# A change to a kernel

A Trainium2 kernel in Tile. Each change is traced through the code before it is run; then its result is given, and at the end why.

## The reference

~~~python
import numpy as np
import jax
import jax.numpy as jnp
def _softmax(x, axis=-1):
    return jax.nn.softmax(x, axis=axis)
def _gelu(x):
    return jax.nn.gelu(x, approximate=True)
def _silu(x):
    return jax.nn.silu(x)
def _sigmoid(x):
    return jax.nn.sigmoid(x)
def _layernorm(x, axis=-1, eps=1e-05):
    m = jnp.mean(x, axis=axis, keepdims=True)
    v = jnp.var(x, axis=axis, keepdims=True)
    return (x - m) / jnp.sqrt(v + eps)
def _scatter_add(tgt, idx, src, axis=0):
    return tgt.at[idx].add(src)
def _segment_sum(src, seg, n):
    return jax.ops.segment_sum(src, seg, n)
kernel_name = 'mk_gnn_resnorm_d1_gnn_r8_3df9fb'
def setup_inputs(seed: int=0):
    np.random.seed(seed)
    _w = jnp.asarray
    def _rec_inputs():
        import jax
        import jax.numpy as jnp
        _gk = jax.random.key(seed)
        x = -0.0006008 + 1.001 * jax.random.normal(jax.random.fold_in(_gk, 1), (6250, 128), jnp.float32)
        src = jax.random.randint(jax.random.fold_in(_gk, 2), (100000,), 0, 6250, jnp.int32)
        dst = jax.random.randint(jax.random.fold_in(_gk, 3), (100000,), 0, 6250, jnp.int32)
        _o = jnp.argsort(dst, stable=True)
        src = src[_o]
        dst = dst[_o]
        edge_attr_128 = 0.000167468 + 1.0002 * jax.random.normal(jax.random.fold_in(_gk, 11), (100000, 128), jnp.float32)
        return (x, src, dst, edge_attr_128)
    x, src, dst, edge_attr_128 = _rec_inputs()
    def _L0_gnn_setup():
        import jax, jax.numpy as jnp
        import numpy as np
        N_NODES = 2500
        N_EDGES = 40000
        D = 128
        LN_EPS = 1e-05
        key = jax.random.key(seed)
        k1, k2, k3, k4 = jax.random.split(key, 4)
        x = jax.random.normal(k1, (N_NODES, D), dtype=jnp.float32)
        edge_index = jax.random.randint(k2, (2, N_EDGES), 0, N_NODES, dtype=jnp.int64)
        edge_attr = jax.random.normal(k3, (N_EDGES, D), dtype=jnp.float32)
        W = jax.random.normal(k4, (3 * D, D), dtype=jnp.float32) / np.sqrt(3 * D)
        b = jnp.zeros((D,), dtype=jnp.float32)
        gamma = jnp.ones((D,), dtype=jnp.float32)
        beta = jnp.zeros((D,), dtype=jnp.float32)
        return {'x': x, 'edge_index': edge_index, 'edge_attr': edge_attr, 'W': W, 'b': b, 'gamma': gamma, 'beta': beta}
    _L0_gnn_all = _L0_gnn_setup()
    _L0_gnn_in = {k: v for k, v in _L0_gnn_all.items() if k in ('W', 'b', 'gamma', 'beta')}
    del _L0_gnn_all
    return {'x': x, 'src': src, 'dst': dst, 'edge_attr_128': edge_attr_128, 'L0_gnn_W': _L0_gnn_in['W'], 'L0_gnn_b': _L0_gnn_in['b'], 'L0_gnn_gamma': _L0_gnn_in['gamma'], 'L0_gnn_beta': _L0_gnn_in['beta']}
def reference(x, src, dst, edge_attr_128, L0_gnn_W, L0_gnn_b, L0_gnn_gamma, L0_gnn_beta):
    import jax
    import jax.numpy as jnp
    def _L0_gnn_ref(x, edge_index, edge_attr, W, b, gamma, beta):
        import jax, jax.numpy as jnp
        import numpy as np
        N_NODES = 2500
        N_EDGES = 40000
        D = 128
        LN_EPS = 1e-05
        row, col = (edge_index[0], edge_index[1])
        msg_in = jnp.concatenate([x[row], x[col], edge_attr], axis=-1)
        h = msg_in @ W + b
        mu = jnp.mean(h, axis=-1, keepdims=True)
        var = jnp.mean(jnp.square(h - mu), axis=-1, keepdims=True)
        h = (h - mu) * jax.lax.rsqrt(var + LN_EPS) * gamma + beta
        msg = jax.nn.relu(h)
        out = jax.ops.segment_sum(msg, row, num_segments=x.shape[0])
        return out
    edge_index = jnp.stack([src, dst])
    x = _layernorm(x + _L0_gnn_ref(x, edge_index, edge_attr_128, L0_gnn_W, L0_gnn_b, L0_gnn_gamma, L0_gnn_beta), axis=-1)
    return x
_drawn_inputs = setup_inputs
def setup_inputs(seed=0):
    import zlib
    import numpy as np
    out = dict(_drawn_inputs(seed))
    spreads = {'L0_gnn_b': (0.0, 0.1), 'L0_gnn_gamma': (1.0, 0.2), 'L0_gnn_beta': (0.0, 0.1)}
    factors = {}
    for name, (base, spread) in spreads.items():
        noise = np.random.default_rng([zlib.crc32(name.encode()), seed]).standard_normal(out[name].shape)
        drawn = base * np.exp(spread * noise) if base else spread * noise
        out[name] = jnp.asarray(drawn.astype(out[name].dtype))
    for name, factor in factors.items():
        out[name] = (out[name] * factor).astype(out[name].dtype)
    return out
~~~

## The kernel

This version passes the check below. Parts that the changes do not touch are left out, as marked.

~~~python
from contextlib import ExitStack
import concourse.bass as bass
import concourse.tile as tile
from concourse import mybir
from concourse._compat import with_exitstack
from concourse.masks import make_identity
F32 = mybir.dt.float32
BF16 = mybir.dt.bfloat16
F16 = mybir.dt.float16
I32 = mybir.dt.int32
AF = mybir.ActivationFunctionType
ALU = mybir.AluOpType
AX = mybir.AxisListType
P = 128
D = 128
# ... lines 16 to 18 left out
TILES = 782
LAST = E - (TILES - 1) * P
NB, BN = 50, 125
RUN = 8
NPAD = 6400
PT = 4
WN = 42
TABLES = [(0, 512), (0, 1536), (0, NPAD)]
PIECES = 196
# ... lines 28 to 43 stand in the diff
ROW = 132
ACW = 130
MAGIC = 12582912.0
BIG = 1.0e4
def first_tiles():
    out = [0]
    for n, _, _, _ in SPLITS:
# ... lines 51 to 56 stand in the diff
    return t.unsqueeze(2).to_broadcast([t.shape[0], t.shape[1], n])
def row_bc(t, n):
    return t.unsqueeze(1).to_broadcast([t.shape[0], n, t.shape[1]])
def flat(t):
    return t.rearrange("p t d -> p (t d)")
def fast_path(ctx, tc, io, bad_d):
    nc = tc.nc
    first_tile = first_tiles()
    const = ctx.enter_context(tc.tile_pool(name="const", bufs=1))
    dram = ctx.enter_context(tc.tile_pool(name="dram", bufs=1, space=bass.MemoryType.DRAM))
# ... lines 67 to 74 stand in the diff
    early = ExitStack()
    setup = early.enter_context(tc.tile_pool(name="setup", bufs=1))
    proj_pool = early.enter_context(tc.tile_pool(name="proj", bufs=2))
    xT_of = {}
    def load_x(g, k):
        xT = proj_pool.tile([P, XG * P], F32, name="xT", bufs=3)
        n = min(XG * P, (NPAD, TABLES[1][1])[k] - g * XG * P)
        nc.sync.dma_start(xT[:, :n], io[("xT", "xN")[k]][:, g * XG * P:g * XG * P + n])
        xT_of[g, k] = xT
    n0 = SPLITS[0][3][0]
# ... lines 85 to 92 left out
    eps = const.tile([P, 1], F32, name="eps")
# ... lines 94 to 116 left out
    ident = const.tile([P, P], F32, name="ident")
# ... lines 118 to 125 left out
    iota_p, zero_p, at = beside[:, 0:P], beside[:, P:P + 1], beside[:, P + 8:P + 8 + NB]
    part = const.tile([P, 1], F32, name="part")
    before = const.tile([P, P], BF16, name="before")
    ident_h = const.tile([P, P], BF16, name="ident_h")
# ... lines 130 to 133 left out
    def constants():
# ... lines 135 to 138 left out
        nc.vector.tensor_scalar(before, iota_row, part, None, op0=ALU.is_gt)
        nc.vector.tensor_copy(spare, spare_i)
        nc.vector.tensor_scalar(over_w[:, 0:1], part, WN - 0.5, float(WN), op0=ALU.is_gt,
                                op1=ALU.mult)
        nc.vector.tensor_scalar(over_w[:, 1:2], part, 2 * WN - 0.5, float(WN), op0=ALU.is_gt,
                                op1=ALU.mult)
        nc.vector.tensor_tensor(part_w, part, over_w[:, 0:1], op=ALU.subtract)
        nc.vector.tensor_tensor(part_w, part_w, over_w[:, 1:2], op=ALU.subtract)
        nc.vector.tensor_copy(ident_h, ident)
        nc.vector.tensor_copy(ident_f16, ident)
# ... lines 149 to 161 stand in the diff
    w = const.tile([P, 3, D], F32, name="w")
    bias = const.tile([P, D], F32, name="bias")
    def signs():
        nc.vector.tensor_scalar(sgn, gamma_bc, 0.0, 2.0, op0=ALU.is_ge, op1=ALU.mult)
        nc.vector.tensor_scalar(sgn, sgn, -1.0, None, op0=ALU.add)
    def weights(j0, j1):
        nc.vector.tensor_reduce(wsum[:, j0:j1], w3[:, j0:j1, :], axis=AX.X, op=ALU.add)
        nc.vector.tensor_scalar(wmean[:, j0:j1], wsum[:, j0:j1], 1.0 / D, None, op0=ALU.mult)
        for j in range(j0, j1):
# ... lines 171 to 177 left out
    bkt = const.tile([P, TILES], F32, name="bkt")
    bkt_h = const.tile([P, TILES], BF16, name="bkt_h")
    sloc = const.tile([P, TILES], F32, name="sloc")
    src_f = setup.tile([P, TILES], F32, name="src_f")
    def source_blocks(t0, t1):
        c = slice(t0, t1)
        nc.vector.tensor_copy(src_f[:, c], src_i[:, c])
        nc.vector.tensor_scalar(sloc[:, c], src_f[:, c], 0.5, 1.0 / NB, op0=ALU.add, op1=ALU.mult)
        nc.vector.tensor_scalar(sloc[:, c], sloc[:, c], -0.5, MAGIC, op0=ALU.add, op1=ALU.add)
        nc.vector.tensor_scalar(sloc[:, c], sloc[:, c], -MAGIC, None, op0=ALU.add)
        nc.vector.scalar_tensor_tensor(bkt[:, c], sloc[:, c], -float(NB), src_f[:, c],
                                       op0=ALU.mult, op1=ALU.add)
        nc.vector.tensor_copy(bkt_h[:, c], bkt[:, c])
# ... lines 191 to 202 stand in the diff
    bad = const.tile([P, 5], F32, name="bad")
    nc.vector.memset(bad, 0.0)
    ones_f = const.tile([P, 1], F32, name="ones_f")
    nc.vector.memset(ones_f, 1.0)
    dst_f = setup.tile([HALF, 2, PT * P], F32, name="dst_f")
    drel = setup.tile([HALF, 2, PT * P], BF16, name="drel")
    def windows(k):
        if k == 0:
            nc.vector.tensor_copy(flat(dst_f), flat(dst_i))
# ... lines 212 to 245 left out
    acc = tabs.tile([P, NB, ACW], F32, name="acc")
    n_proj = [-(-NB // XG), TABLES[1][1] // (XG * P)]
    n_banks = 0
    def project(g, k):
        nonlocal n_banks
        t0 = g * XG
# ... lines 252 to 260 left out
        full = ps[:, :m, :]
        if k == 0:
            o = [xa[:, t0:t0 + m, i * D:(i + 1) * D] for i in range(3)]
            full_t = proj_pool.tile([P, XG, D], F32, name="full", bufs=2)
            full = full_t[:, :m, :]
# ... lines 266 to 272 left out
        rest_t = proj_pool.tile([P, XG, D], F32, name="rest", bufs=2)
        rest = rest_t[:, :m, :]
        nc.vector.tensor_tensor(rest, full, o[0], op=ALU.subtract)
# ... lines 276 to 280 left out
        if k == 1:
            n0 = g * XG * P
            for (lo, hi), t in zip(TABLES[:2], xb_d):
                if lo <= n0 < hi:
                    nc.sync.dma_start(
                        dram_ap(t, (n0 - lo) * D, [[XG * D, P], [(hi - lo) * D, 3], [1, XG * D]]),
                        xb_t.rearrange("p i t d -> p i (t d)"))
        if k == 2:
            nc.sync.dma_start(
                dram_ap(xb_d[2], t0 * D, [[NB * D, P], [NPAD * D, 3], [1, m * D]]),
                xb_t[:, :, :m, :].rearrange("p i t d -> p i (t d)"))
        yield
    room = [const.tile([P, NB], F32, name=f"room{s}") for s in range(len(SPLITS))]
    place_i = const.tile([P, TILES], I32, name="place_i")
# ... lines 295 to 301 stand in the diff
        oh_v, sc_v, far_v = [
            bass.AP(tensor=t.tensor, offset=t.offset, ap=[list(t.ap[0]), [T, NB], [1, T]])
            for t in (oh, sc, far)]
        early = t0 < SPLITS[0][3][0] + SPLITS[0][3][1]
        parts = [(0, NB)] if early else [(0, NB // 2), (NB // 2, NB)]
        for b0, b1 in parts:
            nc.vector.tensor_tensor(oh_v[:, b0:b1, :], row_bc(bkt_h[:, t0:t0 + T], b1 - b0),
                                    col_bc(iota_p[:, b0:b1], T), op=ALU.is_equal)
            yield
        for b0, b1 in parts:
# ... lines 312 to 316 left out
        end = place_pool.tile([P, NB + 1], F32, name="end")
        nc.vector.memset(end[:, 0:1], 0.0)
        nc.vector.tensor_copy(end[:, 1:], sc_v[:, :, T - 1])
        cnt = place_pool.tile([P, NB], BF16, name="cnt")
        nc.vector.tensor_tensor(cnt, end[:, 1:], end[:, :NB], op=ALU.subtract)
        yield
        ps = counts
# ... lines 324 to 329 stand in the diff
        for b0, b1 in parts:
            nc.vector.tensor_tensor(far_v[:, b0:b1, :], oh_v[:, b0:b1, :],
                                    col_bc(at[:, b0:b1], T), op=ALU.mult)
            yield
        nc.vector.tensor_tensor(sc_v, sc_v, oh_v, op=ALU.mult)
        pos_t = place_pool.tile([P, TMAX], F32, name="pos")
        pos = pos_t[:, :T]
        if t0 == 0:
# ... lines 338 to 340 left out
        else:
            yield
            sums = counts
# ... lines 344 to 350 left out
            nc.vector.tensor_reduce(pos, sums[:, :PG * T].rearrange("p (g t) -> p t g", g=PG),
                                    axis=AX.X, op=ALU.add)
        place = place_pool.tile([P, TMAX], F32, name="place")
        nc.vector.scalar_tensor_tensor(place[:, :T], pos, 2.0, bkt[:, t0:t0 + T],
                                       op0=ALU.mult, op1=ALU.add)
        over = place_pool.tile([P, TMAX], F32, name="over")
# ... lines 357 to 363 stand in the diff
        yield
    def check_early():
        n = place_pool.tile([P, NB], F32, name="n_edges")
# ... lines 367 to 382 stand in the diff
        nc.vector.tensor_reduce(bad_n, counts[0:1, 0:5].unsqueeze(1), axis=AX.X, op=ALU.add)
        nc.vector.tensor_copy(bad_d, bad_n)
    HS, DG = 8, 2
    hs_all = [const.tile([P, PT, ROW], F32, name=f"hs{i}") for i in range(HS)]
    for h in hs_all:
        nc.gpsimd.memset(h[:, :, D:ROW], 0.0)
    held = {}
    def edge_loads(q, queue=None):
        if q % DG or q >= PIECES:
            return
        t0 = q * PT
        g = min(DG, PIECES - q)
        eT = edge.tile([P, DG * PT * P], F32, name="eT", bufs=3)
        db = edge.tile([P, DG * PT * P], BF16, name="db", bufs=3)
# ... lines 397 to 416 left out
    def edge_hot(q):
# ... lines 418 to 421 left out
        db = held[q // DG][1][:, c0:c0 + m * P]
        if q < BY_PE:
            db = psum.tile([P, PT * P], F32, name="sel", bufs=BANKS["sel"])
# ... lines 425 to 428 left out
    def edges(s, q):
        t0 = q * PT
        m = min(PT, TILES - t0)
        c0 = q % DG * PT * P
        eT = held[q // DG][0][:, c0:c0 + m * P]
        oh, win = held.pop(("oh", q)), held.pop(("win", q))
        hp = psum.tile([P, PT, P], F32, name="hp", bufs=2)
        for j in range(m):
            at = slice(j * P, (j + 1) * P)
            nc.tensor.matmul(hp[:, j, :], eT[:, at], w[:, 2, :], start=j == 0, stop=False,
                             skip_group_check=True)
        for j in range(m):
            at = slice(j * P, (j + 1) * P)
            nc.tensor.matmul(hp[:, j, :], oh[:3 * WN, at], win[:3 * WN, :],
                             start=False, stop=j == m - 1, skip_group_check=True)
        held["hp", q] = hp
    def scatters(s, q):
        t0 = q * PT
        m = min(PT, TILES - t0)
        hs, hp = hs_all[q % HS], held.pop(("hp", q))
        evict = nc.scalar.copy(hs[:, :m, 0:D], hp[:, :m, :])
        nc.scalar.copy(hs[:, :m, D], sloc[:, t0:t0 + m])
        for j in range(m):
# ... lines 452 to 476 stand in the diff
    beta2 = const.tile([P, D], F32, name="beta2")
    def cuts():
        t = beta2
        nc.vector.tensor_tensor(g2, gamma_bc, sgn, op=ALU.mult)
        nc.vector.tensor_scalar(t, g2, 1.0e-30, None, op0=ALU.max)
        nc.vector.reciprocal(t, t)
        nc.vector.tensor_tensor(t, t, beta_bc, op=ALU.mult)
        nc.vector.tensor_scalar(t, t, -1.0, BIG, op0=ALU.mult, op1=ALU.min)
        nc.vector.tensor_scalar(cut, t, -BIG, None, op0=ALU.max)
# ... lines 486 to 550 stand in the diff
            self.std[g] = std
        def root(self, g):
            m = self.groups[g][1]
            self.rstd[g] = late["blk"].tile([P, PT], F32, name="rstd", bufs=4)
            nc.vector.reciprocal(self.rstd[g][:, :m], self.std[g][:, :m])
# ... lines 556 to 593 stand in the diff
                                               accum_out=total[:, j:j + 1])
# ... lines 595 to 628 stand in the diff
        for _ in range(n):
            next(g, None)
    n_step = 8
    pieces = []
    for s in range(n_split):
        t = first_tile[s]
        for T in SPLITS[s][3]:
            pieces.append((t / PT, places(s, t, T), T, s))
# ... lines 637 to 645 left out
    groups = [project(0, 1)]
# ... lines 647 to 672 left out
    todo = [(g, 1) for g in range(1, n_proj[1])]
    todo += [(g, k) for g in range(n_proj[0]) for k in (2, 0)]
    loads = {2 * g + n_proj[1] - 4: (g, 0) for g in range(1, n_proj[0])}
    n_todo = len(todo)
    others = {1: lambda: bases(range(1, len(TABLES))),
# ... lines 678 to 681 left out
    steps_at = {}
    free = 9
    for n, (want, g, T, s) in enumerate(pieces):
# ... lines 685 to 688 left out
        elif n == 2:
# ... lines 690 to 693 left out
        assert at_slots[-1] < want
        for x in at_slots:
            steps_at.setdefault(x, []).append(g)
# ... lines 697 to 748 stand in the diff
            while ahead <= min(q + 4, 3 + q + q // 3):
# ... lines 750 to 760 stand in the diff
                run(g)
            work(n - 1)
            if s == 0:
                if todo and q % 4 != 3:
                    groups = groups[-5:] + [project(*todo.pop(0))]
# ... lines 766 to 805 stand in the diff
            f[i - 3].stats()
        if at(i - 4):
            f[i - 4].norm()
        if at(i - 3):
            f[i - 3].middle()
        if at(i):
            x[i].root(0)
# ... lines 813 to 834 stand in the diff
@with_exitstack
def gnn_resnorm_kernel(ctx, tc, io):
    nc = tc.nc
    keep = ctx.enter_context(tc.tile_pool(name="keep", bufs=1))
    bad_t = keep.tile([1, 1], I32, name="bad_t")
    with ExitStack() as inner:
        fast_path(inner, tc, io, bad_t)
# ... lines 842 to 847 left out
G_GROUP = 4
G_NODES = 8
def general_path(ctx, tc, io):
# ... lines 851 to 854 left out
    const = ctx.enter_context(tc.tile_pool(name="g_const", bufs=1))
    dram = ctx.enter_context(tc.tile_pool(name="g_dram", bufs=1, space=bass.MemoryType.DRAM))
    psum = ctx.enter_context(tc.tile_pool(name="g_psum", bufs=2, space=bass.MemoryType.PSUM))
# ... lines 858 to 860 left out
    groups = [(b0, min(G_NODES, NB - b0)) for b0 in range(0, NB, G_NODES)]
# ... lines 862 to 865 left out
    ident = const.tile([P, P], F32, name="g_ident")
# ... lines 867 to 876 left out
    eps = const.tile([P, 1], F32, name="g_eps")
# ... lines 878 to 880 left out
    before = const.tile([P, P], F32, name="g_before")
    nc.vector.tensor_scalar(before, kmm, 0.0, None, op0=ALU.is_ge)
# ... lines 883 to 886 left out
    with tc.tile_pool(name="g_node", bufs=2) as node:
# ... lines 888 to 891 left out
        for b0, n in groups:
# ... lines 893 to 909 left out
        parts = P if n else E - e0
# ... lines 911 to 914 left out
    with tc.tile_pool(name="g_load", bufs=2) as load, tc.tile_pool(name="g_work", bufs=2) as work:
        for e0, parts, n in chunks:
# ... lines 917 to 931 left out
            for j0 in range(0, n, G_GROUP):
# ... lines 933 to 962 left out
                eT = work.tile([P, G_GROUP, P], F32, name="g_eT")
# ... lines 964 to 1005 left out
    with tc.tile_pool(name="g_fin", bufs=2) as fin:
        for b0, n in groups:
# ... lines 1008 to 1039 left out
    xblk = xp.reshape(P, NB * D)
    xT = xp.reshape(P, NB, D).transpose(2, 1, 0).reshape(D, NB * P)
    n_all = TABLES[1][1]
# ... lines 1043 to 1046 left out
    eT = np.pad(ea, ((0, pad), (0, 0))).T
# ... lines 1048 to 1056 left out
    io = {k[3:]: nc.dram_tensor(k, v.shape, mybir.dt.from_np(v.dtype), kind="ExternalInput").ap()
          for k, v in arrays.items()}
# ... lines 1059 to 1063 left out
~~~

## The check

Each version is built for the chip and then run in the instruction-level simulator with its race detector on. The run must end, and the outputs must be finite and agree with the reference within bounds. A version can fail by a data race, a semaphore race, a deadlock, NaN or inf, wrong values, a read of memory that it has not written, or a refusal by the build. The simulator fills memory that was never written with NaN and refuses most reads of bytes that still belong to an earlier tile. Tile gives a tile its slot at its first write; tiles of one tag take their slots in the order in which the code first writes them, while other ready work may be reordered; a deadlock over slots is found when the kernel is built. The race detector takes semaphore waits and drains, with what follows from them, as order. Queue order serves between TensorE's matmuls and transposes, except in the row-tile case below; on another engine it does not order a compute instruction's write after an earlier compute instruction's read, whatever the distance. It also counts as data races, when nothing orders them, two engines on one PSUM bank and 32-partition quadrant, reads included; two matmuls from different row tiles of one tiling mode into one bank and quadrant; and two Pool instructions in which different Q7 cores both read or both write the same 16 partitions, the cores being counted from each operand's start partition. A wait on an engine's compute instruction covers its earlier compute instructions. Most reads of SBUF or PSUM bytes last written under another tensor's name are refused, padding included.

## Change 1, to the kernel above

~~~diff
--- before.py
+++ after.py
@@ -28,16 +28,20 @@
 TABLE_FROM = [0, 13, 45, PIECES]
 HALF = PIECES // 2
 BANKS = {"hp": 2, "sel": 3, "tr": 1}
-SPLITS = [(164, 4, 320, [12, 24, 43, 43, 42]),
-          (168, 4, 320, [42, 42, 42, 42]),
-          (168, 4, 320, [42, 42, 42, 42]),
-          (164, 4, 320, [41, 41, 41, 41]),
-          (118, 3, 192, [40, 39, 39])]
+SPLITS = [(188, 4, 384, [12, 24, 38, 38, 38, 38]),
+          (192, 4, 384, [39, 39, 38, 38, 38]),
+          (140, 3, 256, [35, 35, 35, 35]),
+          (96, 2, 176, [32, 32, 32]),
+          (48, 1, 72, [24, 24]),
+          (44, 1, 64, [22, 22]),
+          (40, 1, 56, [40]),
+          (34, 1, 44, [34])]
+FREE = 2
 EARLY = 19
 TMAX = 43
 BY_PE = 2
-FN = 2
-BY_DVE = [(0,), (0,), (0,), (0,), ()]
+UB = 4
+RING = 40
 PG = 7
 PG_AT = 192
 XG = 4
@@ -51,6 +55,13 @@
         out.append(out[-1] + n)
     assert out[-1] == TILES
     return out
+def first_rows():
+    out = [0]
+    for _, k, _, _ in SPLITS:
+        out.append(out[-1] + k * P)
+    return out
+ROWS = first_rows()
+CAP = ROWS[-1]
 def dram_ap(t, offset, ap):
     return bass.AP(tensor=t.tensor, offset=t.offset + offset, ap=ap)
 def col_bc(t, n):
@@ -67,8 +78,7 @@
     psum = ctx.enter_context(tc.tile_pool(name="psum", bufs=1, space=bass.MemoryType.PSUM))
     xb_d = [dram.tile([3, hi - lo, D], BF16, name=f"xb_d{k}") for k, (lo, hi) in enumerate(TABLES)]
     drel_d = dram.tile([PIECES, PT * P], BF16, name="drel_d")
-    sorted_d = [dram.tile([NB * k * P + n * P, ROW], F32, name=f"sorted{s}")
-                for s, (n, k, _, _) in enumerate(SPLITS)]
+    sorted_d = dram.tile([NB * CAP + TILES * P, ROW], F32, name="sorted")
     tabs = ctx.enter_context(tc.tile_pool(name="tabs", bufs=1))
     place_pool = ctx.enter_context(tc.tile_pool(name="place", bufs=1))
     edge = ctx.enter_context(tc.tile_pool(name="edge", bufs=2))
@@ -149,13 +159,22 @@
     empty = const.tile([P, RUN, ROW], F32, name="empty")
     nc.gpsimd.memset(empty, 0.0)
     nc.gpsimd.memset(empty[:, :, D:D + 1], 200.0)
-    def clear(s, p0, n, queue):
+    written = mybir.DependencyInfo(mybir.DependencyClass.Sync, mybir.DependencyReason.DATA)
+    def behind(i, earlier):
+        tc.add_manual_dep(i.ins, earlier.name, written, reason="rows of the sorted table")
+    clears, last_scatters = {}, {s: [] for s in range(len(SPLITS))}
+    def clear(s, p0, queue):
         _, k, f, _ = SPLITS[s]
         parts = 2 * (k * P - f) // RUN
-        return queue.dma_start(
-            dram_ap(sorted_d[s], 2 * (p0 * k * P + f) * ROW,
-                    [[RUN * ROW, parts], [2 * k * P * ROW, n], [1, RUN * ROW]]),
-            row_bc(flat(empty[:parts, :, :]), n))
+        i = queue.dma_start(
+            dram_ap(sorted_d, 2 * (p0 * CAP + ROWS[s] + f) * ROW,
+                    [[RUN * ROW, parts], [1, RUN * ROW]]),
+            flat(empty[:parts, :, :]))
+        for z in range(min(s, FREE)):
+            tc.declare_no_dep(i.ins, group=f"scatter{z}", reason="see check_room")
+        tc.add_to_no_dep_group(f"clear{s}", i.ins)
+        clears[s, p0] = i.ins
+        return i
     sgn = const.tile([P, D], F32, name="sgn")
     wsum = const.tile([P, 4], F32, name="wsum")
     wmean = const.tile([P, 4], F32, name="wmean")
@@ -191,12 +210,13 @@
         nc.vector.tensor_scalar(src_f[:, c], bkt[:, c], 0.5, -0.25, op0=ALU.mult, op1=ALU.add)
         nc.vector.tensor_scalar(src_f[:, c], src_f[:, c], MAGIC, None, op0=ALU.add)
         nc.vector.tensor_scalar(src_f[:, c], src_f[:, c], -MAGIC, None, op0=ALU.add)
-        for s, (_, k, _, _) in enumerate(SPLITS):
+        nc.vector.scalar_tensor_tensor(bkt[:, c], src_f[:, c], 2.0 * CAP - 2.0, bkt[:, c],
+                                       op0=ALU.mult, op1=ALU.add)
+        for s in range(1, len(SPLITS)):
             u0, u1 = max(t0, first_tile[s]), min(t1, first_tile[s + 1])
             if u0 < u1:
-                nc.vector.scalar_tensor_tensor(bkt[:, u0:u1], src_f[:, u0:u1],
-                                               2.0 * k * P - 2.0, bkt[:, u0:u1],
-                                               op0=ALU.mult, op1=ALU.add)
+                nc.vector.tensor_scalar(bkt[:, u0:u1], bkt[:, u0:u1], 2.0 * ROWS[s], None,
+                                        op0=ALU.add)
         if t1 == TILES:
             for p0 in range(LAST, P, 32):
                 nc.vector.memset(bkt_h[p0:p0 + 32, TILES - 1:TILES], 99.0)
@@ -295,7 +315,7 @@
     for r in room:
         nc.vector.memset(r, -1.0)
     def places(s, t0, T):
-        cap = SPLITS[s][1] * P
+        cap = CAP - ROWS[s]
         oh = place_pool.tile([P, NB, TMAX], BF16, name="oh")
         sc = place_pool.tile([P, NB, TMAX], BF16, name="sc")
         far = place_pool.tile([P, NB, TMAX], F16, name="far")
@@ -324,6 +344,9 @@
         nc.tensor.matmul(ps[:, 0:NB], before, cnt, start=True, stop=True)
         nc.tensor.matmul(ps[:, NB:2 * NB], ones_h, cnt, start=True, stop=True)
         yield
+        if s and t0 == first_tile[s]:
+            nc.vector.tensor_scalar(room[s], room[s - 1], -float(SPLITS[s - 1][1] * P), -1.0,
+                                    op0=ALU.add, op1=ALU.max)
         nc.vector.tensor_tensor(at, room[s], ps[:, 0:NB], op=ALU.add)
         nc.vector.tensor_tensor(room[s], room[s], ps[:, NB:2 * NB], op=ALU.add)
         nc.vector.tensor_tensor(at, at, end[:, :NB], op=ALU.subtract)
@@ -357,7 +380,7 @@
         nc.vector.tensor_scalar(over[:, :T], pos, cap - 0.5, None, op0=ALU.is_gt)
         other = place_pool.tile([P, TMAX], F32, name="other")
         nc.vector.scalar_tensor_tensor(other[:, :T], spare[:, :T],
-                                       float(NB * cap + (t0 - first_tile[s]) * P),
+                                       float(NB * CAP + t0 * P),
                                        place[:, :T], op0=ALU.add, op1=ALU.subtract)
         nc.vector.tensor_tensor(other[:, :T], other[:, :T], over[:, :T], op=ALU.mult)
         nc.vector.tensor_tensor(place_i[:, t0:t0 + T], place[:, :T], other[:, :T], op=ALU.add)
@@ -367,16 +390,20 @@
         nc.vector.tensor_scalar(n, room[0], SPLITS[0][2] - 0.5, None, op0=ALU.is_gt)
         nc.vector.tensor_reduce(bad[:, 4:5], n.unsqueeze(1), axis=AX.X, op=ALU.max)
     def check_room(s):
-        for s, r in [(s, room[s])]:
-            _, k, f, _ = SPLITS[s]
-            n = place_pool.tile([P, NB], F32, name="n_edges")
-            nc.vector.tensor_scalar(n, r, 1.0, None, op0=ALU.add)
-            lo = place_pool.tile([P, NB], F32, name="lo")
-            nc.vector.tensor_scalar(lo, n, float(f), None, op0=ALU.is_lt)
-            nc.vector.scalar_tensor_tensor(lo, n, float(k * P), lo, op0=ALU.is_gt, op1=ALU.add)
-            red = place_pool.tile([P, 1], F32, name="red")
-            nc.vector.tensor_reduce(red, lo.unsqueeze(1), axis=AX.X, op=ALU.max)
-            nc.vector.tensor_tensor(bad[:, 2:3], bad[:, 2:3], red, op=ALU.add)
+        _, k, f, _ = SPLITS[s]
+        lo = place_pool.tile([P, NB], F32, name="lo")
+        nc.vector.tensor_scalar(lo, room[s], f - 1.5, None, op0=ALU.is_lt)
+        most = None
+        if s < FREE:
+            most = k * P + SPLITS[s + 1][2]
+        elif s + 1 == len(SPLITS):
+            most = k * P
+        if most is not None:
+            nc.vector.scalar_tensor_tensor(lo, room[s], most - 0.5, lo, op0=ALU.is_gt,
+                                           op1=ALU.add)
+        red = place_pool.tile([P, 1], F32, name="red")
+        nc.vector.tensor_reduce(red, lo.unsqueeze(1), axis=AX.X, op=ALU.max)
+        nc.vector.tensor_tensor(bad[:, 2:3], bad[:, 2:3], red, op=ALU.add)
     def all_checks():
         nc.tensor.matmul(counts[0:1, 0:5], ones_f, bad, start=True, stop=True)
         bad_n = const.tile([1, 1], F32, name="bad_n")
@@ -452,25 +479,50 @@
             t = t0 + j
             parts = P if t < TILES - 1 else LAST
             i = nc.gpsimd.indirect_dma_start(
-                out=sorted_d[s][:, :],
+                out=sorted_d[:, :],
                 out_offset=bass.IndirectOffsetOnAxis(ap=place_i[:parts, t:t + 1], axis=0),
                 in_=hs[:parts, j, :], in_offset=None,
             )
-            tc.declare_no_dep(i.ins, group=f"scatter{s}", reason="rows of different edges")
+            for z in range(s + 1):
+                tc.declare_no_dep(i.ins, group=f"scatter{z}", reason="rows of different edges")
+            for z in range(s):
+                tc.declare_no_dep(i.ins, group=f"load{z}", reason="rows of an earlier split")
+            if s < FREE:
+                for z in range(s + 1, n_split):
+                    tc.declare_no_dep(i.ins, group=f"clear{z}", reason="see check_room")
             tc.add_to_no_dep_group(f"scatter{s}", i.ins)
+            last_scatters[s].append(i.ins)
+            if t == first_tile[s] and s:
+                for (z, _), c in clears.items():
+                    if z == s or s == FREE:
+                        behind(i, c)
             if q < EARLY:
-                tc.declare_no_dep(i.ins, group="clear", reason="see check_early")
+                tc.declare_no_dep(i.ins, group="clear0", reason="see check_early")
                 tc.add_to_no_dep_group("early", i.ins)
     late = {}
     def open_late():
         early.close()
         late["blk"] = ctx.enter_context(tc.tile_pool(name="blk", bufs=2))
         late["fin"] = ctx.enter_context(tc.tile_pool(name="fin", bufs=2))
-        late["msg"] = [late["blk"].tile([P, KMAX, ACW], F32, name=f"msg{i}", bufs=1)
+        late["msg"] = [late["blk"].tile([P, 2 * PT, ACW], F32, name=f"msg{i}", bufs=1)
                        for i in range(MS)]
+        late["sq"] = late["blk"].tile([P, D], F32, name="sq", bufs=1)
+        late["hl"] = late["blk"].tile([P, RING, ROW], F32, name="hl", bufs=1)
+        late["ohe"] = late["blk"].tile([P, RING, P], F32, name="ohe", bufs=1)
         for m in late["msg"]:
             nc.vector.memset(m[:, :, D:ACW], 1.0)
-    KMAX = 2 * max(k for _, k, _, _ in SPLITS)
+    class Ring:
+        def __init__(self):
+            self.next, self.used = 0, []
+        def take(self, n):
+            r0 = self.next if self.next + n <= RING else 0
+            self.next = r0 + n
+            assert all(r0 + n <= a or a + m <= r0 for a, m in self.used), "ring is full"
+            self.used.append((r0, n))
+            return r0
+        def give(self, r0, n):
+            self.used.remove((r0, n))
+    hl_ring, ohe_ring = Ring(), Ring()
     MS = 2
     cut = const.tile([P, D], F32, name="cut")
     g2 = const.tile([P, D], F32, name="g2")
@@ -486,65 +538,78 @@
         nc.vector.tensor_scalar(t, t, BIG, None, op0=ALU.is_lt)
         nc.vector.tensor_tensor(g2, g2, t, op=ALU.mult)
         nc.vector.tensor_tensor(beta2, beta_bc, t, op=ALU.mult)
-    loaded = {}
-    def load_pair(s, p):
-        k = 2 * SPLITS[s][1]
-        pair = late["blk"].tile([P, KMAX, ROW], F32, name="hl", bufs=4)
-        nc.sync.dma_start(flat(pair[:, :k, :]),
-                          dram_ap(sorted_d[s], p * k * P * ROW, [[k * ROW, P], [1, k * ROW]]))
-        loaded[s, p] = pair
-    class Pair:
-        def __init__(self, s, p):
-            self.s, self.p, self.k = s, p, 2 * SPLITS[s][1]
-            self.msg = late["msg"][(s * NB // 2 + p) % MS]
+    class Unit:
+        def __init__(self, s, p0, n_pairs, number):
+            self.s, self.p0, self.np, self.number = s, p0, n_pairs, number
+            self.kp = 2 * SPLITS[s][1]
+            self.k = self.kp * n_pairs
+            self.b0, self.nb = 2 * p0, 2 * n_pairs
             m = -(-self.k // -(-self.k // PT))
             self.groups = [(j0, min(m, self.k - j0)) for j0 in range(0, self.k, m)]
-            self.sel, self.std, self.rstd = {}, {}, {}
+            self.length = 2 * len(self.groups)
+            self.sel, self.std, self.rstd, self.pa = {}, {}, {}, {}
+        def block(self, j):
+            return self.b0 + 2 * (j // self.kp) + j % self.kp % 2
+        def load(self):
+            self.h0 = hl_ring.take(self.k)
+            self.hl = late["hl"][:, self.h0:self.h0 + self.k, :]
+            i = nc.sync.dma_start(
+                self.hl.rearrange("p (n k) d -> p n (k d)", n=self.np),
+                dram_ap(sorted_d, 2 * (self.p0 * CAP + ROWS[self.s]) * ROW,
+                        [[self.kp * ROW, P], [2 * CAP * ROW, self.np], [1, self.kp * ROW]]))
+            for z in range(self.s + 1, n_split):
+                tc.declare_no_dep(i.ins, group=f"scatter{z}", reason="rows of a later split")
+            tc.add_to_no_dep_group(f"load{self.s}", i.ins)
+            for p in range(self.p0, self.p0 + self.np):
+                behind(i, clears[self.s, p])
+            for x in last_scatters[self.s][-16:]:
+                behind(i, x)
         def ones(self):
-            blk, k = late["blk"], self.k
-            self.hl = loaded.pop((self.s, self.p))
-            self.ohe = blk.tile([P, KMAX, P], F32, name="ohe", bufs=4)
-            nc.vector.tensor_tensor(self.ohe[:, :k, :],
-                                    self.hl[:, :k, D:D + 1].to_broadcast([P, k, P]),
+            k = self.k
+            self.o0 = ohe_ring.take(k)
+            self.ohe = late["ohe"][:, self.o0:self.o0 + k, :]
+            nc.vector.tensor_tensor(self.ohe, self.hl[:, :, D:D + 1].to_broadcast([P, k, P]),
                                     row_bc(iota_p, k), op=ALU.is_equal)
         def turn(self):
-            self.ohn = late["blk"].tile([P, KMAX, P], BF16, name="ohn", bufs=2)
+            self.ohn = late["blk"].tile([P, 2 * PT, P], BF16, name="ohn", bufs=2)
             half = self.ohe.bitcast(BF16)
-            for j0, m in [(0, self.k)]:
-                tr = psum.tile([P, PT, P], F32, name="tr", bufs=BANKS["tr"]).bitcast(BF16)
-                tr = tr.rearrange("p t (h d) -> p (t h) d", h=2)
-                for j in range(m):
-                    nc.tensor.transpose(tr[:, j, :], half[:, j0 + j, 1::2], ident_h)
-                self.tr = tr
+            tr = psum.tile([P, PT, P], F32, name="tr", bufs=BANKS["tr"]).bitcast(BF16)
+            self.tr = tr.rearrange("p t (h d) -> p (t h) d", h=2)
+            for j in range(self.k):
+                nc.tensor.transpose(self.tr[:, j, :], half[:, j, 1::2], ident_h)
         def turned(self):
             nc.scalar.copy(self.ohn[:, :self.k, :], self.tr[:, :self.k, :])
+        def by_dve(self, g):
+            return self.s < n_split - 3 and (g == 0 if len(self.groups) > 1 else self.number % 2)
         def pick(self, g):
             j0, m = self.groups[g]
-            name = "hp" if self.s == n_split - 1 and g % 2 else "sel"
-            sel = psum.tile([P, PT, P], F32, name=name, bufs=BANKS[name])
-            rows = self.hl[:, j0:j0 + m, 0:D]
-            on_pe = g not in BY_DVE[self.s]
+            sel = psum.tile([P, PT, P], F32, name="sel", bufs=BANKS["sel"])
+            on_pe = not self.by_dve(g)
             if on_pe:
-                nc.tensor.matmul(sel[:, :m, :], ident, rows, start=True, stop=False)
+                nc.tensor.matmul(sel[:, :m, :], ident, self.hl[:, j0:j0 + m, 0:D],
+                                 start=True, stop=False)
             for j in range(m):
-                b = 2 * self.p + (j0 + j) % 2
+                b = self.block(j0 + j)
                 for i in range(3):
                     nc.tensor.matmul(sel[:, j, :], self.ohn[:, j0 + j, :],
                                      xa[:, b, i * D:(i + 1) * D],
                                      start=not on_pe and i == 0,
                                      stop=(j == m - 1 and i == 2) if on_pe else i == 2)
             self.sel[g] = sel
+            if on_pe and g == len(self.groups) - 1:
+                hl_ring.give(self.h0, self.k)
         def rest(self, g):
-            if g in BY_DVE[self.s]:
+            if self.by_dve(g):
                 j0, m = self.groups[g]
                 sel = self.sel[g][:, :m, :]
                 nc.vector.tensor_tensor(sel, sel, self.hl[:, j0:j0 + m, 0:D], op=ALU.add)
+                if g == len(self.groups) - 1:
+                    hl_ring.give(self.h0, self.k)
         def square(self, g):
             blk, m = late["blk"], self.groups[g][1]
             ss = blk.tile([P, PT], F32, name="ss", bufs=4)
-            sq = blk.tile([P, PT, P], F32, name="sq")
             for j in range(m):
-                nc.scalar.activation(sq[:, j, :], self.sel[g][:, j, :], AF.Square,
+                nc.scalar.activation(late["sq"], self.sel[g][:, j, :], AF.Square,
                                      accum_out=ss[:, j:j + 1])
             std = blk.tile([P, PT], F32, name="std", bufs=4)
             nc.scalar.activation(std[:, :m], ss[:, :m], AF.Sqrt, bias=eps, scale=1.0 / D)
@@ -556,38 +621,65 @@
         def scale(self, g):
             j0, m = self.groups[g]
             rstd = self.rstd[g]
+            self.msg = late["msg"][self.number % MS]
             for j in range(m):
                 nc.vector.scalar_tensor_tensor(self.msg[:, j0 + j, 0:D], self.sel[g][:, j, :],
                                                rstd[:, j:j + 1], cut, op0=ALU.mult, op1=ALU.max)
-        def sums(self):
-            k = self.k
-            pa_t = psum.tile([P, 512], F32, name="pa")
-            self.pa = pa_t[:, :2 * ACW].rearrange("p (h d) -> p h d", h=2)
+        def sums(self, i):
+            if self.s == n_split - 1 and (self.number + i) % 2:
+                pa_t = psum.tile([P, PT, P], F32, name="hp", bufs=BANKS["hp"])
+                pa_t = flat(pa_t)
+            else:
+                pa_t = psum.tile([P, 512], F32, name="pa")
+            self.pa[i] = pa_t[:, :2 * ACW].rearrange("p (h d) -> p h d", h=2)
             for h in range(2):
-                for j in range(h, k, 2):
-                    nc.tensor.matmul(self.pa[:, h, :], self.ohe[:, j, :], self.msg[:, j, :],
-                                     start=(j == h), stop=(j == k - 2 + h))
-        def add(self):
-            b = 2 * self.p
+                for j in range(h, self.kp, 2):
+                    t = i * self.kp + j
+                    nc.tensor.matmul(self.pa[i][:, h, :], self.ohe[:, t, :], self.msg[:, t, :],
+                                     start=(j == h), stop=(j == self.kp - 2 + h))
+            if i == self.np - 1:
+                ohe_ring.give(self.o0, self.k)
+        def add(self, i):
+            b = self.b0 + 2 * i
             if self.s == 0:
-                nc.vector.tensor_copy(acc[:, b:b + 2, :], self.pa)
+                nc.vector.tensor_copy(acc[:, b:b + 2, :], self.pa[i])
             else:
-                nc.vector.tensor_tensor(acc[:, b:b + 2, :], acc[:, b:b + 2, :], self.pa,
+                nc.vector.tensor_tensor(acc[:, b:b + 2, :], acc[:, b:b + 2, :], self.pa[i],
                                         op=ALU.add)
+        def steps(self):
+            last = len(self.groups) - 1
+            out = []
+            for i in range(self.np):
+                out.append((15 + 2 * last - (self.np - 1 - i), 0, lambda i=i: self.add(i)))
+                out.append((13 + 2 * last + i, 3, lambda i=i: self.sums(i)))
+            for g in range(last + 1):
+                out.append((11 + g, 2 - g, lambda g=g: (self.root(g), self.scale(g))))
+                out.append((9 + g, 5 - g, lambda g=g: self.square(g)))
+                out.append((7 + 2 * g, 6 + g, lambda g=g: self.rest(g)))
+                out.append((6 + 2 * g, 9 - g, lambda g=g: self.pick(g)))
+            out += [(4, 10, self.turned), (2, 11, self.turn), (0, 12, self.ones),
+                    (-LEAD, 13, self.load)]
+            return out
     class Finish:
-        def __init__(self, b0, n):
-            self.b0, self.n = b0, n
+        def __init__(self, b0, n, number):
+            self.b0, self.n, self.number = b0, n, number
+        def load(self):
+            xs = edge.tile([P, DG * PT * P], BF16, name="db", bufs=3)
+            self.xs = xs.bitcast(F32).rearrange("p (t d) -> p t d", t=UB)
+            nc.sync.dma_start(flat(self.xs[:, :self.n, :]),
+                              io["xblk"][:, self.b0 * D:(self.b0 + self.n) * D])
         def begin(self):
             fin, b0, n = late["fin"], self.b0, self.n
-            xs = fin.tile([P, FN, D], F32, name="xs", bufs=3)
-            nc.sync.dma_start(flat(xs), io["xblk"][:, b0 * D:(b0 + n) * D])
-            self.y = fin.tile([P, FN, D], F32, name="y", bufs=6)
+            if self.number % 2 == 0:
+                two = edge.tile([P, DG * PT * P], F32, name="eT", bufs=3)
+                held["y"] = two.rearrange("p (h t d) -> p h t d", h=2, t=UB)
+            self.y = held["y"][:, self.number % 2, :n, :]
             engine = nc.gpsimd if b0 + n < NB else nc.vector
             engine.tensor_tensor(self.y, acc[:, b0:b0 + n, 0:D], row_bc(g2, n), op=ALU.mult)
-            engine.tensor_tensor(self.y, self.y, xs, op=ALU.add)
+            engine.tensor_tensor(self.y, self.y, self.xs[:, :n, :], op=ALU.add)
         def stats(self):
             fin, y = late["fin"], self.y
-            total = fin.tile([P, FN], F32, name="total", bufs=3)
+            total = fin.tile([P, UB], F32, name="total", bufs=3)
             for j in range(self.n):
                 nc.vector.scalar_tensor_tensor(y[:, j, :], beta2, acc[:, self.b0 + j, D:D + 1],
                                                y[:, j, :], op0=ALU.mult, op1=ALU.add,
@@ -595,34 +687,32 @@
             self.total = total
         def middle(self):
             fin, total = late["fin"], self.total
-            self.mean = fin.tile([P, FN], F32, name="mean", bufs=4)
-            nc.vector.tensor_scalar(self.mean, total, -1.0 / D, None, op0=ALU.mult)
+            self.mean = fin.tile([P, UB], F32, name="mean", bufs=4)
+            nc.vector.tensor_scalar(self.mean[:, :self.n], total[:, :self.n], -1.0 / D, None,
+                                    op0=ALU.mult)
         def root(self):
             fin = late["fin"]
-            fsq = fin.tile([P, FN, D], F32, name="fsq")
-            var = fin.tile([P, FN], F32, name="var")
+            var = fin.tile([P, UB], F32, name="var")
             for j in range(self.n):
-                nc.scalar.activation(fsq[:, j, :], self.y[:, j, :], AF.Square,
+                nc.scalar.activation(late["sq"], self.y[:, j, :], AF.Square,
                                      bias=self.mean[:, j:j + 1], accum_out=var[:, j:j + 1])
-            self.std = fin.tile([P, FN], F32, name="fstd", bufs=3)
-            nc.scalar.activation(self.std, var, AF.Sqrt, bias=eps, scale=1.0 / D)
+            self.std = fin.tile([P, UB], F32, name="fstd", bufs=3)
+            nc.scalar.activation(self.std[:, :self.n], var[:, :self.n], AF.Sqrt, bias=eps,
+                                 scale=1.0 / D)
         def norm(self):
             fin = late["fin"]
-            self.rstd = fin.tile([P, FN], F32, name="frstd", bufs=3)
-            nc.vector.reciprocal(self.rstd, self.std)
+            self.rstd = fin.tile([P, UB], F32, name="frstd", bufs=3)
+            nc.vector.reciprocal(self.rstd[:, :self.n], self.std[:, :self.n])
         def moved(self):
             fin = late["fin"]
-            self.shift = fin.tile([P, FN], F32, name="shift", bufs=3)
-            nc.vector.tensor_tensor(self.shift, self.mean, self.rstd, op=ALU.mult)
+            self.shift = fin.tile([P, UB], F32, name="shift", bufs=3)
+            nc.vector.tensor_tensor(self.shift[:, :self.n], self.mean[:, :self.n],
+                                    self.rstd[:, :self.n], op=ALU.mult)
         def end(self):
             y, n = self.y, self.n
-            if self.b0 + n < NB:
-                nc.gpsimd.tensor_tensor(y, y, col_bc(self.rstd[:, :n], D), op=ALU.mult)
-                nc.gpsimd.tensor_tensor(y, y, col_bc(self.shift[:, :n], D), op=ALU.add)
-            else:
-                for j in range(n):
-                    nc.scalar.activation(y[:, j, :], y[:, j, :], AF.Identity,
-                                         bias=self.shift[:, j:j + 1], scale=self.rstd[:, j:j + 1])
+            for j in range(n):
+                nc.scalar.activation(y[:, j, :], y[:, j, :], AF.Identity,
+                                     bias=self.shift[:, j:j + 1], scale=self.rstd[:, j:j + 1])
             nc.sync.dma_start(io["out"][:, self.b0 * D:(self.b0 + n) * D], flat(y))
     n_split = len(SPLITS)
     def run(g, n=1):
@@ -697,52 +787,56 @@
         if n + 1 == len(pieces) or pieces[n + 1][3] != s:
             others[at_slots[-1] + 1] = lambda s=s: check_room(s)
     others[at_slots[-1] + 3] = all_checks
-    pairs = [(s, p) for s in range(n_split - 1) for p in range(NB // 2)]
-    at_work = {}
+    LEAD, LAG, RATE = 6, 5, 2.75
+    units = []
+    for s in range(n_split):
+        step = 2 if SPLITS[s][1] == 1 else 1
+        for p in range(0, NB // 2, step):
+            units.append(Unit(s, p, min(step, NB // 2 - p), len(units)))
+    agenda = {}
+    opens = []
+    n_agenda = 0
+    for u in units:
+        if u.s == n_split - 1:
+            break
+        if u.p0 == 0:
+            opens.append((-(-first_tile[u.s + 1] // PT) + LAG, n_agenda))
+        for off, rank, step in u.steps():
+            agenda.setdefault(n_agenda + LEAD + off, []).append((rank, u.number, step))
+        n_agenda += u.length
+    n_all = max(agenda) + 1
     n_steps = 0
-    FLOW = [(17, lambda x: x.add()), (12, lambda x: (x.root(1), x.scale(1))),
-            (11, lambda x: (x.root(0), x.scale(0))),
-            (15, lambda x: x.sums()), (10, lambda x: x.square(1)), (9, lambda x: x.square(0)),
-            (7, lambda x: x.rest(0)), (9, lambda x: x.rest(1)), (8, lambda x: x.pick(1)),
-            (6, lambda x: x.pick(0)), (4, lambda x: x.turned()), (2, lambda x: x.turn()),
-            (0, lambda x: x.ones()),
-            (-6, None)]
     def work(n):
         nonlocal n_steps
         for _ in range(n):
-            for off, step in FLOW:
-                i = n_steps - LEAD - off
-                if i % 4 or not 0 <= i // 4 < len(pairs):
-                    continue
-                if step is None:
-                    load_pair(*pairs[i // 4])
-                    continue
-                if off == 0:
-                    at_work[i // 4] = Pair(*pairs[i // 4])
-                step(at_work[i // 4])
+            for _, _, step in sorted(agenda.pop(n_steps, []), key=lambda x: x[:2]):
+                step()
             n_steps += 1
-    LEAD, ENDQ, ENDS = 6, 1, 0
-    LAG = 5
-    due = [(first_tile[s] // PT + LAG, (s - 1) * 2 * NB) for s in range(1, n_split)]
-    due.append((-(-TILES // PT) + ENDQ, len(pairs) * 4 + ENDS))
+    paced = 0.0
     def steps_due(q):
-        for (q0, n0), (q1, n1) in zip(due, due[1:]):
-            if q0 <= q < q1:
-                return n0 + (n1 - n0) * (q - q0) // (q1 - q0)
-        return 0
+        nonlocal paced
+        most = next((n for q0, n in opens if q < q0), n_agenda)
+        paced = min(paced + RATE, most)
+        return int(paced)
     cleared = {s: 0 for s in range(n_split)}
-    def clear_pairs(s, n):
-        for p0 in range(cleared[s], min(cleared[s] + n, NB // 2)):
-            i = clear(s, p0, 1, nc.sync)
+    clears_at = {}
+    slot = first_tile[FREE] // PT - 3
+    for s in reversed(range(1, n_split)):
+        slot = min(slot, first_tile[s] // PT - 4)
+        for p in reversed(range(NB // 2)):
+            clears_at.setdefault(int(slot), []).append((s, p))
+            slot -= 0.5
+    assert slot > 2
+    def clear_pairs(which):
+        for s, p in which:
+            i = clear(s, p, nc.sync)
             if s == 0:
                 tc.declare_no_dep(i.ins, group="early", reason="see check_early")
-                tc.add_to_no_dep_group("clear", i.ins)
-            cleared[s] = p0 + 1
+            cleared[s] += 1
     ahead = 3
     for s, (n_tiles, _, _, _) in enumerate(SPLITS):
         p0, p1 = first_tile[s] // PT, -(-first_tile[s + 1] // PT)
-        slots = p1 - p0
-        for i in range(slots):
+        for i in range(p1 - p0):
             q = p0 + i
             for g in groups:
                 run(g)
@@ -750,11 +844,10 @@
                 edge_loads(ahead)
                 edge_window(ahead)
                 ahead += 1
-            if s + 1 < n_split and i >= slots - (30 if s else 26):
-                clear_pairs(s + 1, 1 if slots > NB // 2 else 2)
+            clear_pairs(clears_at.pop(q, []))
             edge_hot(q + 2)
             edges(s, q)
-            n = steps_due(q + 1) - n_steps
+            n = max(steps_due(q + 1) - n_steps, 0)
             work(min(n, 1))
             scatters(s, q)
             for g in steps_at.pop(q, []):
@@ -766,40 +859,32 @@
                     run(groups[-1])
                     if n_todo - len(todo) in loads:
                         load_x(*loads.pop(n_todo - len(todo)))
-                clear_pairs(0, 1 + i % 2 if 1 <= i else 0)
+                if i:
+                    clear_pairs([(0, p) for p in range(cleared[0], NB // 2)][:1 + i % 2])
             if q in others:
                 others.pop(q)()
         if s == 0:
             assert not todo and not loads
-    s, n = n_split - 1, NB // 2
-    x = [Pair(s, p) for p in range(n)]
-    f = [Finish(2 * p, 2) for p in range(n)]
+    x = [u for u in units if u.s == n_split - 1]
+    f = [Finish(u.b0, u.nb, i) for i, u in enumerate(x)]
+    n = len(x)
     def at(p):
         return 0 <= p < n
     def tail(i):
-        if at(i - 1):
-            for g in range(1, len(x[i - 1].groups)):
-                x[i - 1].root(g)
+        if at(i + 4):
+            x[i + 4].load()
+        if at(i + 1):
+            f[i + 1].load()
         if at(i + 2):
             x[i + 2].ones()
-            if at(i + 4):
-                load_pair(s, i + 4)
-        if at(i - 1):
-            for g in range(1, len(x[i - 1].groups)):
-                x[i - 1].scale(g)
         if at(i):
             x[i].pick(0)
             x[i].square(0)
-            for g in range(1, len(x[i].groups)):
-                x[i].pick(g)
         if at(i - 4):
             f[i - 4].root()
         if at(i + 1):
             x[i + 1].turn()
             x[i + 1].turned()
-        if at(i):
-            for g in range(1, len(x[i].groups)):
-                x[i].square(g)
         if at(i - 5):
             f[i - 5].end()
         if at(i - 3):
@@ -813,22 +898,24 @@
         if at(i - 4):
             f[i - 4].moved()
         if at(i - 1):
-            x[i - 1].sums()
+            for j in range(x[i - 1].np):
+                x[i - 1].sums(j)
         if at(i):
             x[i].scale(0)
         if at(i - 1):
-            x[i - 1].add()
+            for j in range(x[i - 1].np):
+                x[i - 1].add(j)
             f[i - 1].begin()
-    n_last = 4 * len(pairs) + LEAD + 18
-    work(4 * len(pairs) - n_steps)
+    work(n_agenda - n_steps)
     for p in range(2):
-        load_pair(s, p)
-    work(n_last - 8 - n_steps)
+        x[p].load()
+    work(n_all - 5 - n_steps)
     tail(-2)
-    work(n_last - 4 - n_steps)
+    work(n_all - 2 - n_steps)
     tail(-1)
-    work(n_last - n_steps)
-    assert not steps_at and not others and all(cleared[s] == NB // 2 for s in cleared)
+    work(n_all - n_steps)
+    assert not (agenda or steps_at or others or clears_at or loads or todo)
+    assert all(cleared[s] == NB // 2 for s in cleared)
     for i in range(n + 6):
         tail(i)
     order.close()
~~~

### Trace

1. Hunks in order.
- `SPLITS`: eight splits; `FREE`, `UB`, `RING` new.
- `ROWS`, `CAP`: row offsets per split.
- `sorted_d`: one DRAM tile for all splits.
- `clear`: one pair per DMA, no-dep groups, `behind`.
- `bkt`: base row from `CAP`, `ROWS`.
- `places`: `cap`, carry into `room[s]`, spare rows.
- `check_room`: new bounds.
- `scatters`: groups and manual edges.
- `open_late`: `msg`, `sq`, `hl`, `ohe` as single tiles; `Ring`.
- `Unit` replaces `Pair`; PSUM tags sel, tr, pa, hp.
- `Finish`: borrows tags db and eT; uses `late["sq"]`.
- Agenda, pacing, `clears_at`.
- `tail`.

2. Constants. Tiles: 188+192+140+96+48+44+40+34 = 782 = `TILES`. `ROWS` = 0, 512, 1024, 1408, 1664, 1792, 1920, 2048, 2176, so `CAP` = 2176. `first_tile` = 0, 188, 380, 520, 616, 664, 708, 748, all multiples of 4. Highest row: 108800 + 100096, exact in fp32. All `T` ≤ 43. `pos` can now reach `cap` = 2176 while `far` is F16, exact to 2048; the running fill stays near 500, so no rounding.

3. Addresses. Scatter row is 2·p·CAP + h + 2·ROWS[s] + 2·pos. Overflow past k·128 lands at the start of the next split's rows, and `room[s] = max(room[s-1] − k·P, −1)` starts behind it. The load reads from `2 * (p0*CAP + ROWS[s])`, 128 × kp rows, and row parity equals `j % kp % 2`, as `block` assumes. `clear` partitions: 32, 32, 32, 20, 14, 16, 18, 21, ending at 2·k·128. Rows below f are written only by scatters. Mean edges per block, 2.56 per tile: 481 (f 384), 491 (384), 358 (256), 246 (176), 123 (72), 113 (64), 102 (56), about 85 (44). The margins are about 4.4 sigma or more, so an unwritten row is possible but unlikely over 400 block-splits.

4. Does a clear race an overflow scatter? For s < 2 the no-dep is declared, and the rows written in split s+1 stay below its f, bounded by `most = k*P + f`. Those bytes are disjoint from the cleared ones. At `t == first_tile[2]` the scatter goes behind every entry of `clears`. Are all issued by then? `slot` starts at 95 − 3 = 92; 175 clears at 0.5 each; split 7 runs 92 to 80, and split 2 starts at 29.5. Split 1 starts at min(17, 43) = 17 and ends with `slot` = 4.5 > 2. All are traced before q = 95. Later scatters of split 2 declare no clear exemption, so Tile tracks them.

5. Do loads see all scatters? `load` keeps Tile's own dependencies on scatter groups ≤ s and adds edges to its clears and the last 16 scatters. Split s+1 scatters are exempt; they write rows ≥ `ROWS[s+1]`, outside the load's range. The first load of split s sits at agenda step `n_agenda` (offset −LEAD + LEAD); `most` caps `paced` at that number until q+1 ≥ end + LAG, so the load is traced after the last scatter. Whether a wait on some DMA completions covers every earlier scatter depends on the builder's handling of no-dep groups; the Trainium skill, "DMA: Bandwidth & Descriptors", states that only the full completion count orders a DMA. This stays an open risk.

6. Ring `hl`, 40 rows. Split 0: k = 8, length 4, load at N, give at `pick(1)` N+14 (rank 8, before load rank 13). At N+16 three earlier units are live; five slots suffice. Split 2: k = 6, slots 0..30, six slots. Split 3: k = 4, length 2, give at N+12 (even) or N+13 (odd); at most six live earlier units, ten slots. Boundary 1→2: 25 units of split 1 follow 25 of split 0, 50 takes over five slots leave `next` = 40; split 2 takes 0, with 16, 24, 32 live; then 6 with 24, 32 live. Boundary 2→3: 25 takes over six slots, last at 0; live 24, 30, 0; takes 6, 10, 14, 18, 22. The take of 22..26 is at offset 8 after the boundary B. Slot 24 belongs to the unit loaded at B−12, given at B+2. Slot 30 (B−8) is given at B+6. Clear.

7. Ring `ohe`: take at N+6, give at `sums` N+21 for two groups, rank 3 before rank 12; three earlier units live at each take. One group: give at N+19 or N+20, seven earlier live of ten slots. Boundary 2→3: slots 24, 30, 0 are given at B+9, B+13, B+17; takes of 22, 26, 30 at B+14, B+16, B+18; the wrap to 0 comes at B+24. Single last units (k = 2) shift `next` but total stays ≤ 32. No assert fires.

8. PSUM banks: hp 2, sel 3, tr 1, pa 1, counts 1 = 8. Tag sel with length 2: pick at 6, scale at 11; the pick three units later is at 12, after the scale. With length 4 and two groups: picks at 6, 8, scales at 11, 12; the slot of pick(0) is reused at 12, that of pick(1) at 14. Tag pa with np = 2: sums(0) 13, add(0) 14 rank 0, sums(1) 14 rank 3, add(1) 15 rank 0, next sums(0) 15. Alternation holds. Boundary 3→4: last np = 1 unit sums 13, adds 15, next sums(0) 15 after it. Boundary 2→3: previous sums at B+17, add B+19; next sums B+19, rank 3 after rank 0. In `tail`, sums(0) and sums(1) take one pa and one hp tile, both added afterwards.

9. Accumulation flags. In `by_dve` groups each `j` chain begins with start and ends before the next; only bits clear, per the Trainium skill, "PSUM — Partial Sum Buffer". `sums` likewise finishes h = 0 first. `turn`: k ≤ 8 bf16 tiles fit one bank.

10. `msg`, two buffers, length 2: scale at 11, last sums at 14, unit+2 scales at 15. Boundary 2→3: unit before last scales B+9, sums B+13; the first split-3 unit scales B+17. The last split-2 unit sums at B+17, and B+2's unit scales at B+19. Safe. Tail start: `x[0].scale` comes after all agenda work.

11. `ohn` bufs 2: turned at 4, pick at 6 (or 8 with length 4), unit+2 turned at 8 with rank 10; at boundary 2→3 last pick(1) is B+10, second split-3 turned B+12.

12. `late["sq"]` is write-only, ScalarE to ScalarE, one tile that Tile tracks.

13. `Finish`. db: 1024 bf16 → 512 fp32 = [4, 128]; loaded at tail i−1, read at i+1, three slots. eT: [2, 4, 128] fp32; tile of f0, f1 is freed by `end` at tails 5, 6; the fourth tile is first written by f6 at tail 7. Last unit has n = 2 and all slices use `:n`. `flat` of a leading slice is contiguous. Tail loads: x0, x1, then `tail(-2)` loads x2; at most eight live, seven of k = 4 and one of k = 2.

14. SBUF, late pools: before hl 16.5 + ohe 16 + sq 4 + xs, y, fsq 11 KiB; after 20.6 + 20 + 0.5 KiB. Smaller. DRAM table 110 MB against about 116 MB before.

15. No certain fault was found. The riskiest new access is the `hl` load from the shared table beside later scatters; it is closed by disjoint row ranges and `behind(i, x)`, `behind(i, clears[...])`. Lines 685–693 set the timing of `places` and are left out. Forecast: a pass, with a data race on `sorted` as the main residual risk.

Verdict before the run: it passes the check (chance of passing: 62 in 100).

### Result

The version passed the check.

## Why change 1 passed

A near version produced NaN or inf:

~~~text
NonfiniteError: sorted_71 has 1716 nan elements, 1.26953125%
~~~

From that version to this one:

~~~diff
--- before.py
+++ after.py
@@ -160,4 +160,8 @@
     nc.gpsimd.memset(empty, 0.0)
     nc.gpsimd.memset(empty[:, :, D:D + 1], 200.0)
+    written = mybir.DependencyInfo(mybir.DependencyClass.Sync, mybir.DependencyReason.DATA)
+    def behind(i, earlier):
+        tc.add_manual_dep(i.ins, earlier.name, written, reason="rows of the sorted table")
+    clears, last_scatters = {}, {s: [] for s in range(len(SPLITS))}
     def clear(s, p0, queue):
         _, k, f, _ = SPLITS[s]
@@ -170,4 +174,5 @@
             tc.declare_no_dep(i.ins, group=f"scatter{z}", reason="see check_room")
         tc.add_to_no_dep_group(f"clear{s}", i.ins)
+        clears[s, p0] = i.ins
         return i
     sgn = const.tile([P, D], F32, name="sgn")
@@ -487,4 +492,9 @@
                     tc.declare_no_dep(i.ins, group=f"clear{z}", reason="see check_room")
             tc.add_to_no_dep_group(f"scatter{s}", i.ins)
+            last_scatters[s].append(i.ins)
+            if t == first_tile[s] and s:
+                for (z, _), c in clears.items():
+                    if z == s or s == FREE:
+                        behind(i, c)
             if q < EARLY:
                 tc.declare_no_dep(i.ins, group="clear0", reason="see check_early")
@@ -551,4 +561,8 @@
                 tc.declare_no_dep(i.ins, group=f"scatter{z}", reason="rows of a later split")
             tc.add_to_no_dep_group(f"load{self.s}", i.ins)
+            for p in range(self.p0, self.p0 + self.np):
+                behind(i, clears[self.s, p])
+            for x in last_scatters[self.s][-16:]:
+                behind(i, x)
         def ones(self):
             k = self.k
~~~

The change merges the per-split tables into one `sorted_d`. Its writers and readers therefore carry several `declare_no_dep` exemptions. The weakest place is the load in `Unit.load`, which must run after the scatters of its own split and after the clears of its pairs.

Rows below `f` are written only by scatters, and the unused rows from `f` up only by `clear`. An early load therefore reads unwritten DRAM, which the simulator fills with NaN.

The rule comes from the Trainium skill, "DMA: Bandwidth & Descriptors": a DMA that reads another DMA's bytes is ordered only by a wait on its completion, and a shared queue does not order them. The code supplies those waits as Sync edges, in `behind(i, clears[self.s, p])` and in `behind(i, x)` over `last_scatters[self.s][-16:]`.

The near version lacks these edges, and also the edges in `scatters` that put the first scatter of a split behind clears; those cannot explain NaN, since a clear and a scatter in the wrong order still leave written bytes. Its message fits one load: 1716 is 13 rows of `ROW` = 132, and 1.26953125% gives 135168 = 128 × 8 × 132 elements, a load of eight rows per partition. The message does not name the late writer; it is likely a scatter. Removing each edge singly was not run.

The earlier passing kernel kept one tile per split and exempted no load. Whether 16 waits cover every earlier scatter on the chip is not settled by this pass.

The trace in hindsight. The forecast was right. Steps 5 and 15 decided it by naming the `behind` edges on the load.

Step 5's "keeps Tile's own dependencies on scatter groups ≤ s" rested on unprinted builder behaviour. The near version shows that automatic tracking alone did not order the load. Step 4's "so Tile tracks them" is the same guess.

Step 3's figures stand: the smallest margin is split 0's, (481 − 384)/√481 ≈ 4.4, and the last split's mean is 4256/50 ≈ 85.

Step 7 has two wrong figures, neither of which changes its conclusion. With one group at most six earlier units, not seven, are live at a take, since a unit takes at N+6 and has given by N+20 before that step's take. The takes 6, 10, 14, 18, 22, 26, 30 and 34 run from B+6 to B+20, so the wrap to 0 comes at B+22, not B+24, which is still after B+17.

Step 14 has one figure wrong: "about 116 MB before" should be 121600 + 100096 rows × 528 B ≈ 117 MB.

The run settles ring capacity, slots and space.

To carry over. When several DRAM tables are merged into one tile and no-dep groups are declared on it, list every writer of each reading DMA's rows and check that a wait of the read, such as one from an explicit Sync edge, covers each of them.
